# First full version of a cross-attention and layer-norm kernel in raw Bass: split-float matmuls, a five-engine pipeline over 16 query chunks, hand-placed semaphores

A Trainium2 kernel in raw Bass, reviewed for correctness before it was run.

## The reference

~~~python
import numpy as np
import jax
import jax.numpy as jnp
def _softmax(x, axis=-1):
    return jax.nn.softmax(x, axis=axis)
def _gelu(x):
    return jax.nn.gelu(x, approximate=True)
def _silu(x):
    return jax.nn.silu(x)
def _sigmoid(x):
    return jax.nn.sigmoid(x)
def _layernorm(x, axis=-1, eps=1e-05):
    m = jnp.mean(x, axis=axis, keepdims=True)
    v = jnp.var(x, axis=axis, keepdims=True)
    return (x - m) / jnp.sqrt(v + eps)
def _scatter_add(tgt, idx, src, axis=0):
    return tgt.at[idx].add(src)
def _segment_sum(src, seg, n):
    return jax.ops.segment_sum(src, seg, n)
kernel_name = 'mk_xattn_seq_d1_seqx_r2_13e2b8'
def setup_inputs(seed: int=0):
    np.random.seed(seed)
    _w = jnp.asarray
    def _rec_inputs():
        import jax
        import jax.numpy as jnp
        _rk = jax.random.key(seed)
        x = -0.0002928 + 1 * jax.random.normal(jax.random.fold_in(_rk, 1), (8, 1024, 512), jnp.float32)
        _lenS = 1024 - jax.random.randint(jax.random.fold_in(_rk, 7), (8,), 0, max(1, 1024 // 4) + 1, jnp.int32)
        _lenS2 = 64 - jax.random.randint(jax.random.fold_in(_rk, 8), (8,), 0, max(1, 64 // 4) + 1, jnp.int32)
        _ctx_1024P = jax.random.normal(jax.random.fold_in(_rk, 11), (8, 16, 512), jnp.float32)
        _ctx_1024c = jax.random.dirichlet(jax.random.fold_in(_rk, 511), 0.3 * jnp.ones((16,), jnp.float32), (8, 64))
        _ctx_1024t = jnp.einsum('bsk,bkd->bsd', _ctx_1024c, _ctx_1024P)
        _ctx_1024t = _ctx_1024t * jax.lax.rsqrt(jnp.mean(jnp.square(_ctx_1024t)) + 1e-12) * 0.953939
        ctx_1024 = -1.39393e-06 + 0.999914 * (_ctx_1024t + 0.3 * jax.random.normal(jax.random.fold_in(_rk, 611), (8, 64, 512), jnp.float32))
        return (x, ctx_1024)
    x, ctx_1024 = _rec_inputs()
    def _L0_xattn_setup():
        import jax, jax.numpy as jnp
        import numpy as np
        D_MODEL = 512
        NUM_HEADS = 16
        D_K = D_MODEL // NUM_HEADS
        LN_EPS = 1e-05
        key = jax.random.key(seed)
        ks = jax.random.split(key, 9)
        B, S = (2, 1024)
        scale = 1.0 / np.sqrt(D_MODEL)
        return {'query': jax.random.normal(ks[0], (B, S, D_MODEL), jnp.float32), 'key': jax.random.normal(ks[1], (B, S, D_MODEL), jnp.float32), 'value': jax.random.normal(ks[2], (B, S, D_MODEL), jnp.float32), 'w_q': jax.random.normal(ks[3], (D_MODEL, D_MODEL), jnp.float32) * scale, 'w_k': jax.random.normal(ks[4], (D_MODEL, D_MODEL), jnp.float32) * scale, 'w_v': jax.random.normal(ks[5], (D_MODEL, D_MODEL), jnp.float32) * scale, 'w_o': jax.random.normal(ks[6], (D_MODEL, D_MODEL), jnp.float32) * scale, 'b_o': jnp.zeros((D_MODEL,), jnp.float32), 'ln_gamma': jnp.ones((D_MODEL,), jnp.float32), 'ln_beta': jnp.zeros((D_MODEL,), jnp.float32)}
    _L0_xattn_all = _L0_xattn_setup()
    _L0_xattn_in = {k: v for k, v in _L0_xattn_all.items() if k in ('w_q', 'w_k', 'w_v', 'w_o', 'b_o', 'ln_gamma', 'ln_beta')}
    del _L0_xattn_all
    return {'x': x, 'ctx_1024': ctx_1024, 'L0_xattn_w_q': _L0_xattn_in['w_q'], 'L0_xattn_w_k': _L0_xattn_in['w_k'], 'L0_xattn_w_v': _L0_xattn_in['w_v'], 'L0_xattn_w_o': _L0_xattn_in['w_o'], 'L0_xattn_b_o': _L0_xattn_in['b_o'], 'L0_xattn_ln_gamma': _L0_xattn_in['ln_gamma'], 'L0_xattn_ln_beta': _L0_xattn_in['ln_beta']}
def reference(x, ctx_1024, L0_xattn_w_q, L0_xattn_w_k, L0_xattn_w_v, L0_xattn_w_o, L0_xattn_b_o, L0_xattn_ln_gamma, L0_xattn_ln_beta):
    import jax
    import jax.numpy as jnp
    def _L0_xattn_ref(query, key, value, w_q, w_k, w_v, w_o, b_o, ln_gamma, ln_beta):
        import jax, jax.numpy as jnp
        import numpy as np
        D_MODEL = 512
        NUM_HEADS = 16
        D_K = D_MODEL // NUM_HEADS
        LN_EPS = 1e-05
        B, S, _ = query.shape
        Q = (query @ w_q.T).reshape(B, S, NUM_HEADS, D_K).transpose(0, 2, 1, 3)
        K = (key @ w_k.T).reshape(B, -1, NUM_HEADS, D_K).transpose(0, 2, 1, 3)
        V = (value @ w_v.T).reshape(B, -1, NUM_HEADS, D_K).transpose(0, 2, 1, 3)
        scores = jnp.einsum('bhqd,bhkd->bhqk', Q, K) / np.sqrt(D_K)
        attn = jax.nn.softmax(scores, axis=-1)
        ctx = jnp.einsum('bhqk,bhkd->bhqd', attn, V)
        ctx = ctx.transpose(0, 2, 1, 3).reshape(B, S, D_MODEL)
        out = ctx @ w_o.T + b_o
        x = out + query
        mu = jnp.mean(x, axis=-1, keepdims=True)
        var = jnp.mean(jnp.square(x - mu), axis=-1, keepdims=True)
        return (x - mu) * jax.lax.rsqrt(var + LN_EPS) * ln_gamma + ln_beta
    x = _L0_xattn_ref(x, ctx_1024, ctx_1024, L0_xattn_w_q, L0_xattn_w_k, L0_xattn_w_v, L0_xattn_w_o, L0_xattn_b_o, L0_xattn_ln_gamma, L0_xattn_ln_beta)
    return x
_drawn_inputs = setup_inputs
def setup_inputs(seed=0):
    import zlib
    import numpy as np
    out = dict(_drawn_inputs(seed))
    spreads = {'L0_xattn_b_o': (0.0, 0.1),
     'L0_xattn_ln_gamma': (1.0, 0.2),
     'L0_xattn_ln_beta': (0.0, 0.1)}
    factors = {}
    for name, (base, spread) in spreads.items():
        noise = np.random.default_rng([zlib.crc32(name.encode()), seed]).standard_normal(out[name].shape)
        drawn = base * np.exp(spread * noise) if base else spread * noise
        out[name] = jnp.asarray(drawn.astype(out[name].dtype))
    for name, factor in factors.items():
        out[name] = (out[name] * factor).astype(out[name].dtype)
    return out
~~~

## The kernel

A first version; none has passed the check yet.

The kernel computes multi-head cross attention for 8 batches of 1024 queries against 64 keys, then the output projection, residual and layer norm, in one launch. Matmul operands are split into a rounded fp32r part and its remainder, so that three fast passes stand in for an fp32 product. Block-diagonal key and value matrices let one matmul serve several heads. Three pipeline stages (Q and scores, probabilities times V, output and norm) work on neighbouring chunks in every step, with the middle steps in a hardware loop per engine.

~~~python
from collections import namedtuple
from contextlib import ExitStack
import concourse.bass as bass
from concourse import mybir
Step = namedtuple("Step", "c odd batch split stage1 stage2 output next_keys next_values")
def cross_attention_kernel(nc, xT, x, ctxT, wqT, wkT, wvT, woT, b_o, gamma, beta, out):
    fp32, fp32r = mybir.dt.float32, mybir.dt.float32r
    ALU, ACT, AX = mybir.AluOpType, mybir.ActivationFunctionType, mybir.AxisListType
    P = 128
    DM, ROWS = xT.shape
    CTX_ROWS = ctxT.shape[1]
    BATCHES, HEADS = 8, 16
    KEYS = CTX_ROWS // BATCHES
    DK = DM // HEADS
    KT = DM // P
    CHUNK = 512
    CHUNKS = ROWS // CHUNK
    G = KT
    HG = HEADS // G
    PAIRS = HG // 2
    UNITS = 2
    UH = UNITS * HG
    TILES = CHUNKS * G
    SCALE = float(DK) ** -0.5
    EPS = 1e-5
    assert CHUNKS == 2 * BATCHES and G == CHUNK // P and 2 * KEYS == P and KT * P == DM
    def step_of(c, odd, batch, whole=False):
        if whole:
            return Step(c, odd, batch, True, True, True, True, not odd, odd)
        return Step(c, odd, batch, c + 2 < CHUNKS, 0 <= c + 1 < CHUNKS, 0 <= c < CHUNKS,
                    0 <= c - 1, not odd and batch + 1 < BATCHES, odd and 0 <= batch < BATCHES)
    def all_steps(eng, slot):
        for c in range(-2, 3):
            for g in range(G):
                slot(step_of(c, c % 2, (c + 1) // 2), g)
        with eng.Fori(1, BATCHES - 2) as i:
            for odd in (1, 0):
                for g in range(G):
                    slot(step_of(2 * i + (2 - odd), odd, i + 1, whole=True), g)
        for c in range(CHUNKS - 3, CHUNKS + 1):
            for g in range(G):
                slot(step_of(c, c % 2, (c + 1) // 2), g)
    def wait(eng, sem, value):
        if not isinstance(value, int) or value > 0:
            eng.wait_ge(sem, value)
    xT_v = xT.rearrange("(k p) n -> k p n", p=P)
    ctxT_v, wqT_v, wkT_v, wvT_v, woT_v = (
        a.rearrange("(k p) n -> k p n", p=P) for a in (ctxT, wqT, wkT, wvT, woT))
    with ExitStack() as ctx:
        def sb(name, shape, dt, stack=ctx):
            return stack.enter_context(nc.sbuf_tensor(name, shape, dt))
        def sem(name):
            return ctx.enter_context(nc.semaphore(name))
        wq_hi, wq_lo = sb("wq_hi", [P, KT, DM], fp32r), sb("wq_lo", [P, KT, DM], fp32r)
        wo_hi, wo_lo = sb("wo_hi", [P, KT, DM], fp32r), sb("wo_lo", [P, KT, DM], fp32r)
        keys_hi, keys_lo = sb("keys_hi", [P, G, CTX_ROWS], fp32r), sb("keys_lo", [P, G, CTX_ROWS], fp32r)
        values = sb("values", [P, BATCHES, HEADS // 2, DK], fp32)
        kbd_hi, kbd_lo = sb("kbd_hi", [P, G, HG * KEYS], fp32r), sb("kbd_lo", [P, G, HG * KEYS], fp32r)
        vbd_hi, vbd_lo = sb("vbd_hi", [P, G, PAIRS * P], fp32r), sb("vbd_lo", [P, G, PAIRS * P], fp32r)
        bias_row, gamma_row, beta_row = (sb(n, [P, DM], fp32) for n in ("bias_row", "gamma_row", "beta_row"))
        ident = sb("ident", [P, P], fp32)
        minus_half = sb("minus_half", [P, 1], fp32)
        xT_raw = sb("xT_raw", [P, KT, CHUNK], fp32)
        x_hi, x_lo = sb("x_hi", [P, 2, KT, CHUNK], fp32r), sb("x_lo", [P, 2, KT, CHUNK], fp32r)
        q_hi, q_lo = sb("q_hi", [P, 2, CHUNK], fp32r), sb("q_lo", [P, 2, CHUNK], fp32r)
        shifted = sb("shifted", [P, UNITS, CHUNK], fp32)
        row_max, row_sum, row_inv = (sb(n, [P, UNITS, UH], fp32) for n in ("row_max", "row_sum", "row_inv"))
        pT_hi, pT_lo = sb("pT_hi", [P, PAIRS, CHUNK], fp32r), sb("pT_lo", [P, PAIRS, CHUNK], fp32r)
        x_raw = sb("x_raw", [P, 2, DM], fp32)
        z = sb("z", [P, 2, DM], fp32)
        y = sb("y", [P, 2, DM], fp32)
        stats = sb("stats", [P, 2, 6], fp32)
        mean_var = sb("mean_var", [P, 2, 2], fp32)
        neg_mean, var_eps, rstd, shift = (sb(n, [P, 2], fp32) for n in ("neg_mean", "var_eps", "rstd", "shift"))
        with ExitStack() as first:
            ctx_raw, wk_raw, wv_raw, wqo_raw = (
                sb(n, [P, KT, DM], fp32, first) for n in ("ctx_raw", "wk_raw", "wv_raw", "wqo_raw"))
        c_hi, c_lo = sb("c_hi", [P, 2, G, CHUNK], fp32r), sb("c_lo", [P, 2, G, CHUNK], fp32r)
        probs = sb("probs", [P, G, G, HG * KEYS], fp32)
        psum = {n: ctx.enter_context(nc.psum_tensor(n, [P, 512], fp32))
                for n in ("ps_q0", "ps_q1", "ps_s0", "ps_s1", "ps_t0", "ps_t1", "ps_c", "ps_o")}
        ps_q = [psum["ps_q0"], psum["ps_q1"]]
        ps_s = [psum["ps_s0"], psum["ps_s1"]]
        ps_t = [psum["ps_t0"], psum["ps_t1"]]
        ps_c, ps_o = psum["ps_c"], psum["ps_o"]
        ps_k = [ps_q[0], ps_q[1], ps_s[0], ps_s[1]]
        ps_v = [ps_t[0], ps_t[1], ps_c, ps_o]
        ctx_loaded, wk_loaded, wv_loaded, wq_loaded, wo_loaded = (
            [sem(f"{n}_loaded{k}") for k in range(KT)] for n in ("ctx", "wk", "wv", "wq", "wo"))
        rows_loaded = sem("rows_loaded")
        xT_loaded = [sem(f"xT_loaded{k}") for k in range(KT)]
        x_loaded = [sem(f"x_loaded{s}") for s in range(2)]
        y_stored = [sem(f"y_stored{s}") for s in range(2)]
        blocks_zeroed, ident_zeroed, ident_done = sem("blocks_zeroed"), sem("ident_zeroed"), sem("ident_done")
        keys_product, keys_hi_done, keys_lo_done = sem("keys_product"), sem("keys_hi_done"), sem("keys_lo_done")
        values_product, values_done = sem("values_product"), sem("values_done")
        wq_hi_done, wq_lo_done, wo_hi_done, wo_lo_done = (
            sem(n) for n in ("wq_hi_done", "wq_lo_done", "wo_hi_done", "wo_lo_done"))
        x_hi_done, x_lo_done = sem("x_hi_done"), sem("x_lo_done")
        q_product, q_hi_done, q_lo_done = sem("q_product"), sem("q_hi_done"), sem("q_lo_done")
        kbd_done, vbd_hi_done, vbd_lo_done = sem("kbd_done"), sem("vbd_hi_done"), sem("vbd_lo_done")
        scores_done, max_done, shifted_done, exp_done = (
            sem(n) for n in ("scores_done", "max_done", "shifted_done", "exp_done"))
        sum_done, inv_done, probs_done = sem("sum_done"), sem("inv_done"), sem("probs_done")
        pT_done, pT_hi_done, pT_lo_done = sem("pT_done"), sem("pT_hi_done"), sem("pT_lo_done")
        c_product, c_hi_done, c_lo_done = sem("c_product"), sem("c_hi_done"), sem("c_lo_done")
        o_product, biased_done, z_done = sem("o_product"), sem("biased_done"), sem("z_done")
        stats_done, mean_var_done, moments_done = sem("stats_done"), sem("mean_var_done"), sem("moments_done")
        rstd_done, shift_done, normed_done, scaled_done, y_done = (
            sem(n) for n in ("rstd_done", "shift_done", "normed_done", "scaled_done", "y_done"))
        def value_blocks(t, half, g):
            return t[64 * half:64 * half + 64, g, :].rearrange("p (x c) -> p x c", c=64)[
                :, 0:4:3, DK * half:DK * half + DK]
        block = ctx.enter_context(nc.Block())
        @block.sync
        def _(sp):
            for k in range(KT):
                sp.dma_start(ctx_raw[:, k, :], ctxT_v[k, :, :]).then_inc(ctx_loaded[k], 16)
                sp.dma_start(wk_raw[:, k, :], wkT_v[k, :, :]).then_inc(wk_loaded[k], 16)
            for k in range(KT):
                sp.dma_start(xT_raw[:, k, :], xT_v[k, :, 0:CHUNK]).then_inc(xT_loaded[k], 16)
                sp.dma_start(wqo_raw[:, k, :], wqT_v[k, :, :]).then_inc(wq_loaded[k], 16)
            for k in range(KT):
                sp.dma_start(wv_raw[:, k, :], wvT_v[k, :, :]).then_inc(wv_loaded[k], 16)
            for row, src in ((bias_row, b_o), (gamma_row, gamma), (beta_row, beta)):
                sp.dma_start(row[:, :], src.partition_broadcast(P)).then_inc(rows_loaded, 16)
            for s in range(2):
                sp.dma_start(x_raw[:, s, :], x[s * P:(s + 1) * P, :]).then_inc(x_loaded[s], 16)
            for k in range(KT):
                sp.wait_ge(wq_lo_done, k + 1)
                sp.dma_start(wqo_raw[:, k, :], woT_v[k, :, :]).then_inc(wo_loaded[k], 16)
            def slot(st, g):
                c = st.c
                tile = 4 * (c - 1) + g
                if not isinstance(c, int) or c + 3 < CHUNKS:
                    wait(sp, x_lo_done, 4 * (c + 2) + g + 1)
                    sp.dma_start(xT_raw[:, g, :], xT_v[g, :, bass.ds(CHUNK * (c + 3), CHUNK)]
                                 ).then_inc(xT_loaded[g], 16)
                if st.output:
                    if not isinstance(c, int) or tile + 2 < TILES:
                        wait(sp, biased_done, tile + 1)
                        sp.dma_start(x_raw[:, g % 2, :], x[bass.ds(P * (tile + 2), P), :]
                                     ).then_inc(x_loaded[g % 2], 16)
                    if not isinstance(c, int) or tile > 0:
                        wait(sp, y_done, tile)
                        sp.dma_start(out[bass.ds(P * (tile - 1), P), :], y[:, 1 - g % 2, :]
                                     ).then_inc(y_stored[1 - g % 2], 16)
            all_steps(sp, slot)
            sp.wait_ge(y_done, TILES)
            sp.dma_start(out[P * (TILES - 1):P * TILES, :], y[:, 1, :]).then_inc(y_stored[1], 16)
            for s in range(2):
                sp.wait_ge(y_stored[s], 16 * TILES // 2)
        @block.tensor
        def _(pe):
            for g in range(G):
                for k in range(KT):
                    if g == 0:
                        pe.wait_ge(wk_loaded[k], 16)
                        pe.wait_ge(ctx_loaded[k], 16)
                    mm = nc.tensor.matmul(ps_k[g][:, :], wk_raw[:, k, g * P:(g + 1) * P], ctx_raw[:, k, :],
                                          start=(k == 0), stop=(k == KT - 1))
                mm.then_inc(keys_product, 1)
            def project_values():
                for b2 in range(BATCHES // 2):
                    for k in range(KT):
                        if b2 == 0:
                            pe.wait_ge(wv_loaded[k], 16)
                        mm = nc.tensor.matmul(ps_v[b2][:, :], ctx_raw[:, k, b2 * P:(b2 + 1) * P], wv_raw[:, k, :],
                                              start=(k == 0), stop=(k == KT - 1))
                    mm.then_inc(values_product, 1)
            def three_passes(dst, pairs):
                last = len(pairs) * 3 - 1
                n = 0
                for (l_hi, l_lo), (r_hi, r_lo) in pairs:
                    for lhs, rhs in ((l_lo, r_hi), (l_hi, r_lo), (l_hi, r_hi)):
                        mm = nc.tensor.matmul(dst, lhs, rhs, start=(n == 0), stop=(n == last))
                        n += 1
                return mm
            def slot(st, g):
                c = st.c
                if st.stage1:
                    n = 4 * (c + 1) + g
                    par = 1 - st.odd
                    if g == 0:
                        wait(pe, x_lo_done, n + 4)
                        if isinstance(c, int) and c == -1:
                            pe.wait_ge(wq_lo_done, KT)
                    if isinstance(c, int) and c == -1:
                        pe.wait_ge(keys_lo_done, g + 1 if g < 2 else 1)
                    wait(pe, q_lo_done, n - 1)
                    three_passes(ps_q[g % 2][:, :], [
                        ((wq_hi[:, k, g * P:(g + 1) * P], wq_lo[:, k, g * P:(g + 1) * P]),
                         (x_hi[:, par, k, :], x_lo[:, par, k, :])) for k in range(KT)]).then_inc(q_product, 1)
                if st.stage2:
                    n = 8 * c + 2 * g
                    wait(pe, probs_done, n + 2)
                    if isinstance(c, int) and c == 0 and g == 0:
                        pe.wait_ge(ident_done, 1)
                        pe.wait_ge(values_done, 4)
                    for pair in range(PAIRS):
                        wait(pe, pT_lo_done, n + pair - 1)
                        for t in range(G):
                            mm = nc.tensor.transpose(ps_t[pair][:, t * P:(t + 1) * P],
                                                     probs[:, g, t, pair * P:(pair + 1) * P], ident[:, :])
                        mm.then_inc(pT_done, 1)
                if st.output:
                    n = 4 * (c - 1) + g
                    par = 1 - st.odd
                    if g == 0:
                        wait(pe, c_lo_done, n + 4)
                        if isinstance(c, int) and c == 1:
                            pe.wait_ge(wo_lo_done, KT)
                    wait(pe, z_done, n)
                    three_passes(ps_o[:, :], [
                        ((c_hi[:, par, k, g * P:(g + 1) * P], c_lo[:, par, k, g * P:(g + 1) * P]),
                         (wo_hi[:, k, :], wo_lo[:, k, :])) for k in range(KT)]).then_inc(o_product, 1)
                if st.stage1:
                    n = 4 * (c + 1) + g
                    wait(pe, q_lo_done, n + 1)
                    if st.odd:
                        wait(pe, kbd_done, 4 * st.batch + g + 1)
                    if isinstance(c, int) and c == -1 and g == 0:
                        pe.wait_ge(keys_lo_done, G)
                    for u in range(UNITS):
                        wait(pe, shifted_done, 2 * n + u - 1)
                        for t in range(2):
                            rows = slice((2 * u + t) * P, (2 * u + t + 1) * P)
                            mm = three_passes(ps_s[u][:, t * 256:(t + 1) * 256], [
                                ((q_hi[:, g % 2, rows], q_lo[:, g % 2, rows]),
                                 (kbd_hi[:, g, :], kbd_lo[:, g, :]))])
                        mm.then_inc(scores_done, 1)
                if st.stage2:
                    n = 4 * c + g
                    wait(pe, pT_lo_done, 2 * n + 2)
                    wait(pe, c_lo_done, n)
                    if not st.odd:
                        wait(pe, vbd_lo_done, 4 * st.batch + g + 1)
                    three_passes(ps_c[:, :], [
                        ((vbd_hi[:, g, pair * P:(pair + 1) * P], vbd_lo[:, g, pair * P:(pair + 1) * P]),
                         (pT_hi[:, pair, :], pT_lo[:, pair, :])) for pair in range(PAIRS)]).then_inc(c_product, 1)
                if isinstance(c, int) and c == -1 and g == G - 1:
                    project_values()
            all_steps(pe, slot)
        @block.scalar
        def _(act):
            def to_hi(dst, src):
                return nc.scalar.activation(dst, src, ACT.Copy)
            for g in range(G):
                act.wait_ge(keys_product, g + 1)
                to_hi(keys_hi[:, g, :], ps_k[g][:, :]).then_inc(keys_hi_done, 1)
            for k in range(KT):
                act.wait_ge(wq_loaded[k], 16)
                to_hi(wq_hi[:, k, :], wqo_raw[:, k, :]).then_inc(wq_hi_done, 1)
            def enter_values(batch, c, g):
                wait(act, c_product, 4 * c + g + 1)
                for half in range(2):
                    src = values[64 * half:64 * half + 64, bass.ds(batch, 1), PAIRS * g:PAIRS * (g + 1), :]
                    last = to_hi(value_blocks(vbd_hi, half, g), src.rearrange("p b r d -> p (b r) d"))
                last.then_inc(vbd_hi_done, 1)
            def slot(st, g):
                c = st.c
                first = isinstance(c, int) and c == -1
                if st.split:
                    n = 4 * (c + 2) + g
                    wait(act, xT_loaded[g], 16 * (c + 3))
                    if g == 0:
                        wait(act, q_product, 4 * c + 4)
                    to_hi(x_hi[:, st.odd, g, :], xT_raw[:, g, :]).then_inc(x_hi_done, 1)
                if st.stage1:
                    n = 4 * (c + 1) + g
                    wait(act, scores_done, 2 * (n - 1))
                    wait(act, q_product, n + 1)
                    to_hi(q_hi[:, g % 2, :], ps_q[g % 2][:, :]).then_inc(q_hi_done, 1)
                if st.stage2:
                    wait(act, c_product, 4 * c + g)
                    for pair in range(PAIRS):
                        wait(act, pT_done, 8 * c + 2 * g + pair + 1)
                        to_hi(pT_hi[:, pair, :], ps_t[pair][:, :]).then_inc(pT_hi_done, 1)
                if st.stage1:
                    n = 8 * (c + 1) + 2 * g
                    wait(act, pT_done, n - 6)
                    for u in range(UNITS):
                        wait(act, shifted_done, n + u + 1)
                        nc.scalar.activation(
                            probs[:, g, 2 * u:2 * u + 2, :],
                            shifted[:, u, :].rearrange("p (t n) -> p t n", t=2),
                            ACT.Exp, scale=SCALE).then_inc(exp_done, 1)
                if st.output:
                    n = 4 * (c - 1) + g
                    s = g % 2
                    wait(act, shift_done, n + 1)
                    wait(act, y_stored[s], 16 * (2 * (c - 1) + g // 2))
                    nc.scalar.activation(y[:, s, :], z[:, s, :], ACT.Identity, bias=shift[:, s:s + 1],
                                         scale=rstd[:, s:s + 1]).then_inc(normed_done, 1)
                if st.stage2:
                    n = 4 * c + g
                    if g == 0:
                        wait(act, o_product, 4 * (c - 1))
                    wait(act, c_product, n + 1)
                    to_hi(c_hi[:, st.odd, g, :], ps_c[:, :]).then_inc(c_hi_done, 1)
                if st.next_keys:
                    wait(act, scores_done, 8 * (c + 1) + 2 * g + 2)
                    if isinstance(c, int) and c == -2 and g == 0:
                        act.wait_ge(keys_lo_done, G)
                        act.wait_ge(blocks_zeroed, 4)
                    for whole, bd in ((keys_hi, kbd_hi), (keys_lo, kbd_lo)):
                        for j in range(HG):
                            rows = slice(DK * j, DK * j + DK)
                            last = to_hi(bd[rows, g, KEYS * j:KEYS * (j + 1)],
                                         whole[rows, g, bass.ds(KEYS * (st.batch + 1), KEYS)].bitcast(fp32))
                    last.then_inc(kbd_done, 1)
                if st.next_values and not first:
                    enter_values(st.batch, c, g)
                if first and g == G - 1:
                    for b2 in range(BATCHES // 2):
                        act.wait_ge(values_product, b2 + 1)
                        for b in range(2):
                            for half in range(2):
                                src = ps_v[b2][KEYS * b:KEYS * (b + 1), :].rearrange(
                                    "p (r h d) -> p r h d", h=2, d=DK)[:, :, half, :]
                                last = nc.scalar.activation(
                                    values[64 * half:64 * half + 64, 2 * b2 + b, :, :], src, ACT.Copy)
                        last.then_inc(values_done, 1)
                    act.wait_ge(values_done, 4)
                    for group in range(G):
                        enter_values(0, c, group)
                    for k in range(KT):
                        act.wait_ge(wo_loaded[k], 16)
                        to_hi(wo_hi[:, k, :], wqo_raw[:, k, :]).then_inc(wo_hi_done, 1)
            all_steps(act, slot)
        @block.vector
        def _(dve):
            def to_lo(dst, whole, hi):
                return nc.vector.tensor_tensor(dst, whole, hi.bitcast(fp32), ALU.subtract)
            for t in (kbd_hi, kbd_lo, vbd_hi, vbd_lo):
                nc.vector.memset(t[:, :, :].bitcast(fp32), 0.0).then_inc(blocks_zeroed, 1)
            for k in range(KT):
                dve.wait_ge(wq_hi_done, k + 1)
                to_lo(wq_lo[:, k, :], wqo_raw[:, k, :], wq_hi[:, k, :]).then_inc(wq_lo_done, 1)
                if k == 0:
                    for g in range(G):
                        dve.wait_ge(keys_hi_done, g + 1)
                        to_lo(keys_lo[:, g, :], ps_k[g][:, :], keys_hi[:, g, :]).then_inc(keys_lo_done, 1)
            def enter_values(batch, g):
                dve.wait_ge(vbd_hi_done, 4 * batch + g + 1)
                for half in range(2):
                    src = values[64 * half:64 * half + 64, bass.ds(batch, 1), PAIRS * g:PAIRS * (g + 1), :]
                    last = to_lo(value_blocks(vbd_lo, half, g), src.rearrange("p b r d -> p (b r) d"),
                                 value_blocks(vbd_hi, half, g))
                last.then_inc(vbd_lo_done, 1)
            def slot(st, g):
                c = st.c
                first = isinstance(c, int) and c == -1
                if st.stage1:
                    n = 4 * (c + 1) + g
                    dve.wait_ge(q_hi_done, n + 1)
                    to_lo(q_lo[:, g % 2, :], ps_q[g % 2][:, :], q_hi[:, g % 2, :]).then_inc(q_lo_done, 1)
                if st.stage2:
                    for pair in range(PAIRS):
                        dve.wait_ge(pT_hi_done, 8 * c + 2 * g + pair + 1)
                        to_lo(pT_lo[:, pair, :], ps_t[pair][:, :], pT_hi[:, pair, :]).then_inc(pT_lo_done, 1)
                if st.output:
                    n = 4 * (c - 1) + g
                    s = g % 2
                    dve.wait_ge(o_product, n + 1)
                    dve.wait_ge(biased_done, n + 1)
                    nc.vector.tensor_tensor(z[:, s, :], ps_o[:, :], z[:, s, :], ALU.add).then_inc(z_done, 1)
                    dve.wait_ge(z_done, n + 1)
                    nc.vector.bn_stats(stats[:, s, :], z[:, s, :]).then_inc(stats_done, 1)
                if st.stage1:
                    n = 8 * (c + 1) + 2 * g
                    for u in range(UNITS):
                        if st.output and u == 1:
                            dve.wait_ge(stats_done, 4 * (c - 1) + g + 1)
                        dve.wait_ge(scores_done, n + u + 1)
                        nc.vector.tensor_reduce(row_max[:, u, :], ps_s[u][:, :].rearrange("p (h k) -> p h k", k=KEYS),
                                                axis=AX.X, op=ALU.max).then_inc(max_done, 1)
                if st.output:
                    n = 4 * (c - 1) + g
                    s = g % 2
                    if not st.stage1:
                        dve.wait_ge(stats_done, n + 1)
                    nc.vector.bn_aggr(mean_var[:, s, :], stats[:, s, :]).then_inc(mean_var_done, 1)
                if st.stage1:
                    n = 8 * (c + 1) + 2 * g
                    for u in range(UNITS):
                        dve.wait_ge(max_done, n + u + 1)
                        wait(dve, exp_done, n + u - 1)
                        nc.vector.tensor_tensor(
                            shifted[:, u, :].rearrange("p (h k) -> p h k", k=KEYS),
                            ps_s[u][:, :].rearrange("p (h k) -> p h k", k=KEYS),
                            row_max[:, u, :].unsqueeze(2).to_broadcast([P, UH, KEYS]),
                            ALU.subtract).then_inc(shifted_done, 1)
                if st.output:
                    n = 4 * (c - 1) + g
                    s = g % 2
                    dve.wait_ge(mean_var_done, n + 1)
                    nc.vector.tensor_scalar(var_eps[:, s:s + 1], mean_var[:, s, 1:2], EPS, None, ALU.add)
                    nc.vector.tensor_scalar(neg_mean[:, s:s + 1], mean_var[:, s, 0:1], -1.0, None,
                                            ALU.mult).then_inc(moments_done, 1)
                if st.stage1:
                    n = 8 * (c + 1) + 2 * g
                    for u in range(UNITS):
                        dve.wait_ge(exp_done, n + u + 1)
                        nc.vector.tensor_reduce(
                            row_sum[:, u, :].rearrange("p (t h) -> p t h", t=2),
                            probs[:, g, 2 * u:2 * u + 2, :].rearrange("p t (h k) -> p t h k", k=KEYS),
                            axis=AX.X, op=ALU.add).then_inc(sum_done, 1)
                if st.stage2:
                    n = 4 * c + g
                    dve.wait_ge(c_hi_done, n + 1)
                    to_lo(c_lo[:, st.odd, g, :], ps_c[:, :], c_hi[:, st.odd, g, :]).then_inc(c_lo_done, 1)
                if st.stage1:
                    n = 8 * (c + 1) + 2 * g
                    dve.wait_ge(sum_done, n + 2)
                    wait(dve, probs_done, n)
                    nc.vector.reciprocal(row_inv[:, :, :], row_sum[:, :, :]).then_inc(inv_done, 1)
                if st.next_values and not first:
                    enter_values(st.batch, g)
                if first and g == G - 1:
                    for group in range(G):
                        enter_values(0, group)
                    for k in range(KT):
                        dve.wait_ge(wo_hi_done, k + 1)
                        to_lo(wo_lo[:, k, :], wqo_raw[:, k, :], wo_hi[:, k, :]).then_inc(wo_lo_done, 1)
            all_steps(dve, slot)
        @block.gpsimd
        def _(pool):
            nc.gpsimd.memset(minus_half[:, :], -0.5)
            nc.gpsimd.memset(ident[:, :], 0.0).then_inc(ident_zeroed, 1)
            pool.wait_ge(ident_zeroed, 1)
            nc.gpsimd.affine_select(out=ident[:, :], in_=ident[:, :], compare_op=ALU.not_equal, fill=1.0,
                                    base=0, pattern=[[-1, P]], channel_multiplier=1).then_inc(ident_done, 1)
            pool.wait_ge(ident_done, 1)
            def slot(st, g):
                c = st.c
                if st.output:
                    n = 4 * (c - 1) + g
                    s = g % 2
                    if isinstance(c, int) and c == 1 and g == 0:
                        pool.wait_ge(rows_loaded, 48)
                    wait(pool, x_loaded[s], 16 * (2 * (c - 1) + g // 2 + 1))
                    wait(pool, normed_done, n - 1)
                    nc.gpsimd.tensor_tensor(z[:, s, :], x_raw[:, s, :], bias_row[:, :], ALU.add
                                            ).then_inc(biased_done, 1)
                if st.split:
                    n = 4 * (c + 2) + g
                    pool.wait_ge(x_hi_done, n + 1)
                    nc.gpsimd.tensor_tensor(x_lo[:, st.odd, g, :], xT_raw[:, g, :],
                                            x_hi[:, st.odd, g, :].bitcast(fp32), ALU.subtract
                                            ).then_inc(x_lo_done, 1)
                if st.output:
                    n = 4 * (c - 1) + g
                    s = g % 2
                    pool.wait_ge(moments_done, n + 1)
                    nc.gpsimd.tensor_tensor(rstd[:, s:s + 1], var_eps[:, s:s + 1], minus_half[:, :], ALU.pow
                                            ).then_inc(rstd_done, 1)
                    pool.wait_ge(rstd_done, n + 1)
                    nc.gpsimd.tensor_tensor(shift[:, s:s + 1], neg_mean[:, s:s + 1], rstd[:, s:s + 1], ALU.mult
                                            ).then_inc(shift_done, 1)
                if st.stage1:
                    pool.wait_ge(inv_done, 4 * (c + 1) + g + 1)
                    for u in range(UNITS):
                        part = probs[:, g, 2 * u:2 * u + 2, :].rearrange("p t (h k) -> p t h k", k=KEYS)
                        inv = row_inv[:, u, :].rearrange("p (t h) -> p t h", t=2)
                        nc.gpsimd.tensor_tensor(part, part, inv.unsqueeze(3).to_broadcast([P, 2, HG, KEYS]),
                                                ALU.mult).then_inc(probs_done, 1)
                if st.output:
                    n = 4 * (c - 1) + g
                    s = g % 2
                    pool.wait_ge(normed_done, n + 1)
                    nc.gpsimd.tensor_tensor(y[:, s, :], y[:, s, :], gamma_row[:, :], ALU.mult
                                            ).then_inc(scaled_done, 1)
                    pool.wait_ge(scaled_done, n + 1)
                    nc.gpsimd.tensor_tensor(y[:, s, :], y[:, s, :], beta_row[:, :], ALU.add
                                            ).then_inc(y_done, 1)
            all_steps(pool, slot)
def kernel(x, ctx_1024, L0_xattn_w_q, L0_xattn_w_k, L0_xattn_w_v, L0_xattn_w_o, L0_xattn_b_o,
           L0_xattn_ln_gamma, L0_xattn_ln_beta):
    import numpy as np
    import concourse.bacc as bacc
    from concourse.bass_utils import run_bass_kernel_spmd
    x = np.asarray(x)
    rows = x.reshape(-1, x.shape[-1])
    ctx_rows = np.asarray(ctx_1024).reshape(-1, x.shape[-1])
    arrays = {"xT": rows.T, "x": rows, "ctxT": ctx_rows.T,
              "wqT": np.asarray(L0_xattn_w_q).T, "wkT": np.asarray(L0_xattn_w_k).T,
              "wvT": np.asarray(L0_xattn_w_v).T, "woT": np.asarray(L0_xattn_w_o).T,
              "b_o": np.asarray(L0_xattn_b_o), "gamma": np.asarray(L0_xattn_ln_gamma),
              "beta": np.asarray(L0_xattn_ln_beta)}
    arrays = {f"in_{name}": np.ascontiguousarray(a) for name, a in arrays.items()}
    nc = bacc.Bacc("TRN2", target_bir_lowering=False, num_devices=1)
    args = [nc.dram_tensor(name, a.shape, mybir.dt.from_np(a.dtype), kind="ExternalInput").ap()
            for name, a in arrays.items()]
    out = nc.dram_tensor("out", rows.shape, mybir.dt.from_np(rows.dtype), kind="ExternalOutput").ap()
    cross_attention_kernel(nc, *args, out)
    result = run_bass_kernel_spmd(nc, [arrays], core_ids=[0])
    return result.results[0]["out"].reshape(x.shape)
~~~

## The check

The check is the build for the chip, then a run in the instruction-level simulator with its race detector on. The run must end, and the outputs must be finite and agree with the reference within bounds. The ways it can end:

A. it passes
B. a data race: two accesses to the same memory (SBUF, PSUM or DRAM) that nothing orders, a PSUM bank conflict among them
C. a semaphore race: a wait that different increments can meet, or an increment or clear that is not ordered with a wait and can change what the wait sees
D. deadlock or hang: instructions wait on each other for ever, whether the build finds the cycle, the simulator stops, or the run times out
E. NaN or inf turns up in an output or on the way
F. wrong values: finite, but they differ from the reference by more than the check allows
G. a read of memory that was never written or still holds another tile's data, or an access out of bounds
H. the build refuses the kernel: no space, an operand or instruction that the hardware rules do not allow, or a check of the builder such as low-precision accumulation
I. the chip stops the program with an error

## The review, before the run

**Trips.** The prologue runs c = -2..2. `Fori(1, BATCHES - 2)` gives i = 1..5 and hence c = 3..12, and the epilogue runs c = 13..16. `batch` equals (c+1)//2 in all three parts. Keys enter at even c for batch+1 (last at c=12, batch 7). Values enter at odd c (last at c=13, batch 7).

**PSUM.** Eight tensors of 2 KiB fill the eight banks.
- `ps_q`: PE waits `q_lo_done` n-1, so tile n-2 has been read by ACT and then DVE.
- `ps_s[u]`: PE waits `shifted_done` 2n+u-1, exactly the previous tile's unit u. The second `start` in the bank clears bits only after the first half is complete.
- `ps_t[pair]` waits `pT_lo_done` n+pair-1, `ps_c` waits `c_lo_done` n, and `ps_o` waits `z_done` n.
- The early key and value products reuse these banks. They are guarded by `keys_lo_done` (1, 2 and G) and `values_done` 4.

DVE always follows ACT on a shared bank, so no two engines meet in one.

**SBUF reuse.**
- `x_hi`: `q_product` 4c+4 covers chunk c, the last user of that parity.
- `q_hi`: `scores_done` 2(n-1).
- `pT_hi`: `c_product` 4c+g.
- `c_hi`: `o_product` 4(c-1).
- `probs`: `pT_done` n-6 = 8c+2g+2, both pairs of the old chunk.
- `kbd`: `scores_done` 8(c+1)+2g+2.
- `vbd`: `c_product` 4c+g+1.
- `row_inv`: `probs_done` n.
- `z`, `rstd`, `shift`, `var_eps`: `normed_done` n-1, reaching DVE through `biased_done`.
- `row_sum`: only DVE touches it. The self-wait on `max_done` lies between the old reciprocal and the new sum.

**Aliased space.** `c_hi` and `c_lo` take the 32 KiB of the four freed raw tensors. `c_hi` at c=0 waits for a `c_product` that PE issues after `project_values()`. The half over `wqo_raw` is written by DVE at c=1, after its own `wo_lo` reads and ACT's `wo_hi`. Every byte is rewritten before it is read.

**Same-engine reads after writes.** z to `bn_stats`, stats to `bn_aggr`, max to shifted, sum to reciprocal, rstd to shift and y to y all have a self-wait. `minus_half` is covered by the wait on `ident_zeroed`.

**DMA counts.** `xT_loaded[g]` is awaited at 16(c+3), with one load in flight. `x_loaded[s]` works the same way. `y_stored[s]` ends at 512 = 16·32, with the last tile stored separately in slot 1. `rows_loaded` waits for all 48.

**Deadlock.** Within a slot the three chains run Q→q_hi→q_lo→S→max→shifted→exp→sum→inv→scale, T→pT_hi→pT_lo→C→c_hi→c_lo, and O→z→aggr→moments→shift→normed→y. Every engine's program order agrees with these chains, and the other waits point to earlier slots or to work of the same slot that does not wait for them. SP's store for tile o-2 needs nothing later than slot o-1. Startup has no cycle either: the wo loads need `wq_lo`, which needs only the earlier loads and the key products.

**Layout.** `value_blocks` picks columns 0–63 of pair 0 and 192–255 of pair 1, offset by 32·half. This matches pT's partition 64·half+key and the group's 128 features. Zeros elsewhere come from the memsets, which ACT awaits with `blocks_zeroed` 4.

**Numerics.** The subtracted maximum, positive SCALE, population variance and eps under pow -0.5 match the reference. The three passes drop only the lo·lo term.

**Space.** About 199 KiB per partition, against roughly 208 KiB usable per the Trainium skill's SBUF page. About 73 semaphores are used.

**Least trust.** The builder's rules, not the schedule:
- `memset(t[:, :, :].bitcast(fp32), 0.0)` writes fp32 into operands of fp32r matmuls.
- `rearrange("p b r d -> p (b r) d")` merges a size-1 dynamic dimension whose stride (256) does not fit r's.
- The stepped slice `0:4:3` must yield two blocks.
- Many register-valued waits sit in one loop body.

Nothing in the code shows that any of these is refused.

A 0.62, B 0.07, C 0.02, D 0.04, E 0.01, F 0.05, G 0.03, H 0.15, I 0.01
Forecast: A

## The result

The version passed the check.

## Why

The check passed, so the build, every ordered access and the values held in that run. No earlier attempt and no run with a part left out is shown. The slip and the redundant waits named below are reasoned from the code and were not run.

**Reused raw tensors.** The live tensors come to about 199 KiB per partition. With the four 8 KiB raw tensors kept as well they would come to about 231 KiB, more than the 224 KiB a partition has, so the build's acceptance implies that space was shared.
- `c_hi` and `c_lo` are allocated before `probs` and together take 32 KiB, which matches the freed space. Exact addresses are not shown.
- The first writes of `c_hi` and `c_lo` wait on a `c_product` at c = 0. PE issues it after `project_values()`, which ends c = -1.
- `c_lo` for odd chunks follows DVE's own `wo_lo` reads.
- With `probs` allocated first, its exponentials at c = -1 could fall on `ctx_raw` before the value products had read it (not run).

**Score banks.** `wait(pe, shifted_done, 2 * n + u - 1)` lets PE refill unit u only after the previous tile's unit u has been reduced and subtracted. It is a second guard: `wait(pe, q_lo_done, n + 1)` just before it already implies that count, because DVE writes the new `q_lo` only after waiting on `exp_done` for both units of the previous tile, and those exponentials wait on `shifted_done`. The two 256-column halves run one after the other, so the second `start` clears the bits of a finished group only.

**Keys and values.**
- `wait(act, scores_done, 8 * (c + 1) + 2 * g + 2)` covers both units of the batch's last chunk before `kbd` changes. PE then waits on `kbd_done` at `4 * st.batch + g + 1`.
- `wait(act, c_product, 4 * c + g + 1)` does the same for `vbd`, and DVE's remainder follows through `vbd_hi_done`.
- From c = 0 on, ACT's waits on `shifted_done` for both units, earlier in the same slot, already imply this `scores_done` count, so it is a second guard.

**Query chunks.** `wait(act, q_product, 4 * c + 4)` keeps ACT off the parity slot until all four Q products of chunk c are done. SP reloads `xT_raw[:, g, :]` only after `x_lo_done`, which follows both readers.

**Output slots.** `wait(pool, normed_done, n - 1)` means tile n-2 has left `z`. DVE then waits on `biased_done`, so `var_eps` and `neg_mean` inherit the same order. Pool's own wait on `normed_done` before it scales `y` in the previous slot already reaches count n, so this wait is a second guard.

**Loop seams.** The prologue ends at c = 2, the loop covers 3 to 12 and the epilogue starts at 13. The recurring thresholds are functions of c, the batch (itself a function of c), g and the unit or pair, so the absolute counts continue across both seams.

**Numbers.** Each remainder is computed against the stored `hi`, so hi plus lo restores the operand to within the rounding of lo, and the passes omit only lo times lo.

The pass does not show the error margin. It also does not show which builder rules the unusual access patterns came close to.

## On a chip

The Trainium skill's TensorE page says it takes a third busy core on a die to trip the peak-current limit, and this launch uses `core_ids=[0]`, so the clock is unlikely to add trouble. Nothing shown compares the simulator's fp32r rounding, `ALU.pow` or Exp with the chip's, so the error there is open. The waits after same-engine writes and the bank ordering in the code address hazards that the skill pages report on silicon, but no chip run is shown.

## The review in hindsight

The forecast was right. What decided it was converting each threshold into the last tile that used the buffer, for example "PE waits `shifted_done` 2n+u-1, exactly the previous tile's unit u", and checking that the c ranges join at 2/3 and 12/13.

The largest remaining doubt, 0.15 on H, went to the builder's rules: the fp32 memsets of fp32r tensors, the merged size-1 dimension, the `0:4:3` slice and the many register-valued waits in one loop body. The build accepted all of them, and no line shown could have closed that doubt beforehand.

One gap is real. On the aliased space the review covered `c_hi` at c = 0 and the half over `wqo_raw`, but not `c_lo` at c = 0, which by allocation order falls on `wv_raw`. It also did not say why `probs`, first written at c = -1 before `project_values()`, stays clear of the raw tensors. The first is covered because `c_lo` waits on `c_hi_done`, which follows the `c_product` issued after `project_values()`; the second follows from the allocation order and sizes. The conclusion stands.

## What to carry to other kernels

In a hand-synchronised pipeline, turn every wait threshold into the last tile that touched the buffer, and check the first, second and last trip together with the seams between unrolled steps and the hardware loop. Where tensors reuse freed space, add up the sizes in allocation order and find the first write of each newcomer, since the order of declarations can decide whether an early write lands on live data. For PSUM, confirm that one engine has finished with a bank before another enters it, and that a second `start` in a bank comes only after the first group is complete.
